# A change to a kernel

A Trainium2 kernel in raw Bass. Each change is traced through the code before it is run; then its result is given, and at the end why.

## The inputs

The reference program's inputs, by name, type and shape:

~~~text
L0_attn_x: float32 [8, 512, 256]
L0_attn_Wq: float32 [256, 1024]
L0_attn_Wk: float32 [256, 1024]
L0_attn_Wv: float32 [256, 1024]
L0_attn_W_pre_th: float32 [16, 16]
L0_attn_W_post_th: float32 [16, 16]
L0_attn_mem_k: float32 [16, 4, 64]
L0_attn_mem_v: float32 [16, 4, 64]
L0_attn_head_scale_params: float32 [1, 16, 1, 1]
L0_attn_Wg: float32 [256, 1024]
L0_attn_bg: float32 [1024]
L0_attn_Wo: float32 [1024, 256]
L0_ffn_cn_w1: float32 [256, 256]
L0_ffn_cn_b1: float32 [256]
L0_ffn_cn_w2: float32 [256, 128]
L0_ffn_cn_b2: float32 [128]
L0_ffn_cn_w3: float32 [128, 64]
L0_ffn_cn_b3: float32 [64]
L0_ffn_cn_w4: float32 [64, 1]
L0_ffn_cn_b4: float32 [1]
L0_ffn_gc_w1: float32 [256, 128]
L0_ffn_gc_b1: float32 [128]
L0_ffn_gc_w2: float32 [128, 64]
L0_ffn_gc_b2: float32 [64]
L0_ffn_gc_w3: float32 [64, 1]
L0_ffn_gc_b3: float32 [1]
L0_ffn_adaptive_range: float32 [1]
~~~

## The kernel

This version passes the check below. Parts that the changes do not touch are left out, as marked.

~~~python
import concourse.bass as bass
from concourse import mybir
import math
from contextlib import ExitStack
F32 = mybir.dt.float32
ALU = mybir.AluOpType
ACT = mybir.ActivationFunctionType
AX = mybir.AxisListType
B, N, D = 8, 512, 256
H, DH, MEM, TOPK = 16, 64, 4, 64
CYCLES = 3
P = 128
TPB = N // P
TILES = B * TPB
IG = 8
GPT = P // IG
GPB = N // IG
PAIRS = H // 2
HD = H * DH
# ... lines 20 to 61 left out
def ffn_phase(nc, tag, X, W, x_dram, out_dram, setup=None, ahead=(), reload=()):
    with ExitStack() as c:
# ... lines 64 to 108 left out
        NU = CYCLES * B
# ... lines 110 to 439 left out
class Setup:
    def __init__(self, nc, c, W, a, x1_dram):
# ... lines 442 to 461 left out
        self.mk = tmp("mk", [H * MEM, 2, DH])
        self.mk2 = tmp("mk2", [H * MEM, DH])
# ... lines 464 to 571 left out
    def build_attention(self, dve):
# ... lines 573 to 590 left out
        ts(self.spread2[:, :], self.spread2[:, :], QK_SCALE * QK_SCALE / DH, 1e-24, ALU.mult,
# ... lines 592 to 622 left out
def attention_phase(nc, W, token_weights, a, x_dram, out_dram, again):
    with ExitStack() as c:
# ... lines 625 to 638 left out
        qk = sb("qk", [P, 2, HD])
# ... lines 640 to 642 left out
        rn = sb("rn", [P, 2, H])
# ... lines 644 to 714 left out
        rn_ready = sem("rn_ready")
        qk_ready = sem("qk_ready")
# ... lines 717 to 722 left out
        NT, NG, NU = TILES, TILES * GPT, 2 * TILES
# ... lines 724 to 743 left out
        def values_at(t, g):
            if g == 14 and t % TPB in (1, 2):
                return ("v", t + 1)
            if g == 14 and t == NT - 1:
# ... lines 748 to 756 left out
        for t in range(NT):
            ahead = t + 1 < NT
# ... lines 759 to 787 left out
        before, last_use = {}, [0, 0]
# ... lines 789 to 800 left out
        def wait_read(eng, *u):
            eng.wait_ge(D_read, max(place[x] for x in u) + 1)
# ... lines 803 to 821 left out
        def _(sp):
            for t in range(XBUFS):
                sp.dma_start(xt[t][:, :], x_dram[t * P:(t + 1) * P, :]).then_inc(x_in[t], 16)
            for n in range(NG):
# ... lines 826 to 835 left out
                if t >= 0 and n % GPT == 6 and t + XBUFS < NT:
# ... lines 837 to 839 left out
            for t in range(NT - 3, NT):
                sp.wait_ge(x_added, t + 1)
                sp.dma_start(out_dram[t * P:(t + 1) * P, :], xt[t % XBUFS][:, :]).then_inc(x_out, 16)
            sp.wait_ge(x_out, 16 * NT)
        @block.tensor
        def _(pe):
# ... lines 846 to 875 left out
            def turn_qk(j, i, what):
                pe.wait_ge(qk_ready, 2 * j + i + 1)
                for half in range(2):
                    def emit():
                        for q in range(4):
                            lo = (4 * half + q) * P
                            last = nc.tensor.transpose(bankD[:, half, q * P:(q + 1) * P], qk[:, i, lo:lo + P],
# ... lines 883 to 932 left out
            def attend(u, pairs):
                t, hh = divmod(u, 2)
                if pairs[0] == 0:
# ... lines 936 to 939 left out
                    if hh:
                        wait_read(pe, ("w", t, 1) if t == NT - 1 else ("v", t + 1, 1))
# ... lines 942 to 944 left out
                for pair in pairs:
                    for jb in range(blocks):
                        for lo in range(2):
                            h = 2 * pair + lo
                            last = nc.tensor.matmul(bankM[64 * lo:64 * lo + 64, pair * HALF:(pair + 1) * HALF],
                                                    V[:, slot(t - blocks + 1 + jb), h * DH:(h + 1) * DH], PT[u % 2][:, jb, h, :],
                                                    start=jb == 0, stop=jb == blocks - 1, skip_group_check=True)
                    if hh:
                        for lo in range(2):
                            h = 2 * pair + lo
                            last = nc.tensor.matmul(
                                bankM[64 * lo:64 * lo + 64, (pair + 1) * HALF - IG:(pair + 1) * HALF],
                                V[:, slot(t + 1), h * DH:(h + 1) * DH], PTtail[:, h, :],
# ... lines 958 to 977 left out
            for n0 in range(0, NG + LAG, 2):
                t, g = divmod(n0, GPT)
                live, ahead = n0 < NG, t + 1 < NT
# ... lines 981 to 1024 left out
                if g == PROJECT_AT and 2 <= t < NT:
# ... lines 1026 to 1029 left out
            project(NT - 2)
            project(NT - 1)
# ... lines 1032 to 1034 left out
        def _(act):
# ... lines 1036 to 1040 left out
            def project_qk(j, i, what):
                if j:
                    act.wait_ge(D_full, place[f"{'qk'[i]}T", j - 1, 1] + 1)
                if 2 * j + i:
                    act.wait_ge(ssq_done, 2 * j + i)
                for half in range(2):
# ... lines 1047 to 1051 left out
                    act_use(act, (what, j, half), lambda: nc.scalar.copy(qk[:, i, cols], bankD[:, half, :]))
# ... lines 1053 to 1059 left out
            def memory_values(j):
# ... lines 1061 to 1063 left out
                with nc.allow_non_contiguous_dma("64 columns a head"):
                    act.dma_start(V[0:MEM, slot(j), :].rearrange("m (h d) -> m h d", d=DH),
# ... lines 1066 to 1148 left out
                    if t:
                        act.wait_ge(attended, 2 * t)
                    else:
                        act.wait_ge(tail_rows_zero, 1)
                    last = nc.scalar.copy(PTtail[0:MEM, :, :], bankT[0:MEM, 0:P].rearrange("p (h i) -> p h i", i=IG))
                last.then_inc(PT_out, 1)
            xT(0)
            project_qk(0, 0, "q")
            project_qk(0, 1, "k")
            qT(0)
            kT(0)
            for q in range(4):
                score(0, q)
            for n0 in range(0, NG + LAG, 2):
                t, g = divmod(n0, GPT)
                live, ahead = n0 < NG, t + 1 < NT
                if live:
                    evict(n0)
                    if g == 0 and ahead:
                        xT(t + 1)
                    if g == 2:
                        score(2 * t + 1, 0)
                    if g == 4:
                        score(2 * t + 1, 1)
                    if early_values(t, g):
                        values(t, "v")
                    if g == 6:
                        score(2 * t + 1, 3)
                    if g == 8 and ahead:
                        qT(t + 1)
                    if g == 12 and ahead:
                        score(2 * t + 2, 1)
                    if g == 14 and ahead:
                        score(2 * t + 2, 3)
                    evict(n0 + 1)
                for n in ranked_in(n0):
                    count_below(n)
                for n in ranked_in(n0 - 2):
                    count_sides(n)
                if n0 >= LAG:
                    out_PT(n0 - LAG)
                    out_PT(n0 + 1 - LAG)
                if live:
                    if g == 0 and ahead:
                        project_qk(t + 1, 0, "q")
                    if g == 2 and ahead:
                        project_qk(t + 1, 1, "k")
                    if g == 4:
                        score(2 * t + 1, 2)
                    if g == 8 and ahead:
                        kT(t + 1)
                    if g == 10 and ahead:
                        score(2 * t + 2, 0)
                    if g == 12 and ahead:
                        score(2 * t + 2, 2)
                    if g == gates_turn(t):
                        gates(t)
                    if values_at(t, g):
                        what, j = values_at(t, g)
                        values(j, what, P if what == "v" else MEM)
                    if g == 14 and t % TPB == 0:
                        memory_values(t)
                for n in (n0 - 2, n0 - 1):
                    if 0 <= n < NG:
                        exp(n)
            act.wait_ge(mem_in, 16 * B)
        @block.gpsimd
        def _(pool):
            def ln_rstd(j):
                pool.wait_ge(xn_stats, j + 1)
                nc.gpsimd.tensor_tensor(rstd[:, :], mv[:, 1:2], W.neghalf[:, 0:1], ALU.pow).then_inc(xn_rstd, 1)
            def copy_halo(j):
                dst = xnT[j % 2][:, :, 0:MEM]
                if j >= 2:
                    wait_read(pool, ("v", j - 2, 1))
                if j == 0:
                    nc.gpsimd.memset(dst, 0.0).then_inc(halo, 1)
                else:
                    wait_read(pool, ("xT", j - 1, 0))
                    nc.gpsimd.tensor_copy(dst, xnT[1 - j % 2][:, :, P:P + MEM]).then_inc(halo, 1)
# ... lines 1229 to 1239 stand in the diff
                nc.gpsimd.tensor_tensor(S[n % SBUFS][:, w - IG:w], S[n % SBUFS][:, w - IG:w], W.diagmask[:, :],
                                        ALU.add).then_inc(masked, 1)
            def threshold(ns):
                cols, steps = ring(ns), in_batch(ns)
                pool.wait_ge(below_done, ranked_upto(ns[-1]))
                nc.gpsimd.tensor_tensor(moved[:, cols], below[:, cols], W.aim_slope[:, steps],
                                        ALU.mult).then_inc(thr_moved, len(ns))
                pool.wait_ge(thr_moved, ranked_upto(ns[-1]))
                nc.gpsimd.tensor_tensor(minus_thr[:, cols], moved[:, cols], W.aim_base[:, steps],
                                        ALU.add).then_inc(thr_ready, len(ns))
            def sides(ns):
                cols = ring(ns)
                pool.wait_ge(signs_done, ranked_upto(ns[-1]))
                nc.gpsimd.tensor_tensor(side[:, cols], signs[:, cols], W.middle[:, in_batch(ns)],
                                        ALU.add).then_inc(side_done, len(ns))
                pool.wait_ge(side_done, ranked_upto(ns[-1]))
                nc.gpsimd.tensor_tensor(order[:, cols], side[:, cols], side[:, cols],
                                        ALU.mult).then_inc(order_done, len(ns))
            def scaled_mix(n):
                pool.wait_ge(E_ready, n + 1)
                if n >= RBUFS:
                    pool.wait_ge(turned, n - RBUFS + 1)
                nc.gpsimd.tensor_scalar(R[n % RBUFS][:, :], W.mixpost[:, :], rinv[:, col(n)], 1.0, ALU.mult,
                                        ALU.mult).then_inc(R_ready, 1)
            ln_rstd(0)
            copy_halo(0)
            nc.gpsimd.memset(PTtail[:, :, :], 0.0).then_inc(tail_rows_zero, 1)
            norm(0, 0)
            norm(0, 1)
            ln_rstd(1)
            for n0 in range(0, NG + LAG, 2):
                t, g = divmod(n0, GPT)
                live, ahead = n0 < NG, t + 1 < NT
                if 0 <= n0 - 2 < NG:
                    m = n0 - 2
                    pool.wait_ge(max_done, m + 2)
                    nc.gpsimd.tensor_scalar(nmax[:, ring((m, m + 1))], rmax[:, ring((m, m + 1))], -1.0, 1.0, ALU.mult,
                                            ALU.mult).then_inc(nmax_ready, 2)
                if live:
                    mask(n0)
                    mask(n0 + 1)
                if ranked_in(n0):
                    threshold(ranked_in(n0))
                if ranked_in(n0 - 2):
                    sides(ranked_in(n0 - 2))
                for n in (n0 - 4, n0 - 3):
                    if 0 <= n < NG:
                        scaled_mix(n)
                for m in (n0 - 2, n0 - 1):
                    if 0 <= m < NG and m % GPB < EBUFS:
                        if m >= EBUFS:
                            pool.wait_ge(turned, m - EBUFS + 1)
                        nc.gpsimd.memset(E[m % EBUFS][:, group_width(m):J], 0.0).then_inc(E_zero, 1)
                if live and ahead:
                    if g == 2:
                        copy_halo(t + 1)
                        norm(t + 1, 0)
                    if g == 4:
                        norm(t + 1, 1)
                if live and g == 8 and t + 2 < NT:
                    ln_rstd(t + 2)
        @block.vector
        def _(dve):
            done = [0]
            def step(ins):
                ins.then_inc(tk, 1)
                done[0] += 1
                return done[0]
            def chain(ins):
                dve.wait_ge(tk, step(ins))
            def ln_stats(j):
                if j:
                    dve.wait_ge(xn_ready, j)
                dve.wait_ge(x_in[j % XBUFS], 16 * (j // XBUFS + 1))
                chain(nc.vector.bn_stats(out=stats[:, :], in_=xt[j % XBUFS][:, :]))
                chain(nc.vector.bn_aggr(out=mv[:, :], in_=stats[:, :]))
                nc.vector.tensor_scalar(mv[:, 1:2], mv[:, 1:2], LN_EPS, None, ALU.add).then_inc(xn_stats, 1)
            def ln_apply(j):
                dve.wait_ge(xn_rstd, j + 1)
                if j:
                    dve.wait_ge(ssq_done, 2 * j)
                nc.vector.tensor_scalar(xn, xt[j % XBUFS][:, :], mv[:, 0:1], rstd[:, 0:1],
                                        ALU.subtract, ALU.mult).then_inc(xn_ready, 1)
            def squares(j, i):
                dve.wait_ge(sq_done, 2 * j + i + 1)
                if j:
# ... lines 1326 to 1331 stand in the diff
                dve.wait_ge(attended, u + 1)
                wait_read(dve, ("g", t, 1))
                gated_ = gate[t % GBUFS][:, :, cols]
                nc.vector.scalar_tensor_tensor(
                    out=gated_, in0=gated_, scalar=1.0,
                    in1=bankM[:, :].rearrange("p (q i) -> p q i", q=PAIRS), op0=ALU.add, op1=ALU.mult).then_inc(gated, 1)
            def residual(t):
                dve.wait_ge(projected, t + 1)
                x = xt[t % XBUFS][:, :]
                nc.vector.tensor_tensor(x, x, bankT[:, D:2 * D], ALU.add).then_inc(x_added, 1)
            def row_max(n):
                dve.wait_ge(masked, n + 1)
                if n >= RING:
                    dve.wait_ge(nmax_ready, n - RING + 1)
                row = S[n % SBUFS][:, 0:group_width(n)]
                if is_ranked(n):
                    dve.wait_ge(thr_ready, ranked_upto(n))
                    nc.vector.tensor_scalar(row, row, minus_thr[:, col(n)], None, ALU.add, ALU.max,
                                            accum_out=rmax[:, col(n)]).then_inc(max_done, 1)
                else:
                    nc.vector.reduce_max(rmax[:, col(n)], row, axis=AX.X).then_inc(max_done, 1)
            def is_split(n):
                return n % GPB >= SPLIT_FROM
            def candidates(n):
                return cand[:, n % GPB - SPLIT_FROM, :]
            def searched(n):
                return candidates(n) if is_split(n) else near[n % 2][:, 0:group_width(n)]
            def select_pair(n0):
                both = (n0, n0 + 1)
                ranked = ranked_in(n0)
                at = {}
                if ranked:
                    cols = ring(ranked)
                    dve.wait_ge(side_done, ranked_upto(ranked[-1]))
                    flipped = step(nc.vector.tensor_scalar(flip[:, cols], side[:, cols].bitcast(I32), 31, 0x7FFFFFFF,
                                                           ALU.arith_shift_right, ALU.bitwise_or))
                    dve.wait_ge(tk, flipped)
                    for n in ranked:
                        w = group_width(n)
                        at[n] = step(nc.vector.tensor_scalar(
                            near[n % 2][:, 0:w].bitcast(I32), S[n % SBUFS][:, 0:w].bitcast(I32), flip[:, col(n)], None,
                            ALU.bitwise_xor))
                    for n in ranked:
                        if is_split(n):
                            piece = group_width(n) // PARTS
                            dve.wait_ge(tk, at[n])
                            for i in range(PARTS):
                                at[n] = step(nc.vector.max(candidates(n)[:, 8 * i:8 * i + 8],
                                                           near[n % 2][:, i * piece:(i + 1) * piece]))
                    for n in ranked:
                        dve.wait_ge(tk, at[n])
                        at[n] = step(nc.vector.max(top[n % 2][:, 0:8], searched(n)))
                    for n in ranked:
                        rest = near[n % 2][:, 0:8 * PARTS] if is_split(n) else searched(n)
                        dve.wait_ge(tk, at[n])
                        at[n] = step(nc.vector.match_replace(out=rest, in_to_replace=top[n % 2][:, 0:8],
                                                             in_values=searched(n), imm_value=-FMAX))
                    for n in ranked:
                        rest = near[n % 2][:, 0:8 * PARTS] if is_split(n) else searched(n)
                        dve.wait_ge(tk, at[n])
                        at[n] = step(nc.vector.max(top[n % 2][:, 8:WINDOW], rest))
                if ranked:
                    dve.wait_ge(order_done, ranked_upto(ranked[-1]))
                    for n in ranked:
                        dve.wait_ge(tk, at[n])
                        nc.vector.scalar_tensor_tensor(
                            out=picked[n % 2][:, :], in0=W.iotaM[:, :], scalar=order[:, col(n)], in1=top[n % 2][:, :],
                            op0=ALU.is_equal, op1=ALU.mult,
                            accum_out=key[:, parity(n), n % GPB:n % GPB + 1]).then_inc(picked_done, 1)
                    dve.wait_ge(picked_done, ranked_upto(ranked[-1]))
                    limited = step(nc.vector.tensor_tensor(
                        limit[:, cols].bitcast(I32), key[:, parity(n0), in_batch(ranked)].bitcast(I32), flip[:, cols],
                        ALU.bitwise_xor))
                for n in both:
                    w = group_width(n)
                    dve.wait_ge(exp_done, n + 1)
                    if n >= RING:
                        dve.wait_ge(R_ready, n - RING + 1)
                    least = MASKED / 2
                    if n in ranked:
                        dve.wait_ge(tk, limited)
                        least = limit[:, col(n)]
                    at[n] = step(nc.vector.scalar_tensor_tensor(
                        out=E[n % EBUFS][:, 0:w], in0=S[n % SBUFS][:, 0:w], scalar=least, in1=E[n % EBUFS][:, 0:w],
                        op0=ALU.is_ge, op1=ALU.mult, accum_out=rsum[:, col(n)]))
                dve.wait_ge(tk, at[n0 + 1])
                nc.vector.reciprocal(rinv[:, ring(both)], rsum[:, ring(both)]).then_inc(E_ready, 2)
            def mark_batch(i):
                kept = key[:, i % 2, FIRST_TOP:GPB]
                split = key[:, i % 2, SPLIT_FROM:GPB].unsqueeze(2).to_broadcast([P, GPB - SPLIT_FROM, PARTS])
                nc.vector.scalar_tensor_tensor(
                    out=near[0][:, 0:PARTS * (GPB - SPLIT_FROM)].rearrange("p (n q) -> p n q", q=PARTS), in0=cand[:, :, 7:8 * PARTS:8], scalar=1.0, in1=split, op0=ALU.mult,
                    op1=ALU.is_le, accum_out=parts_ok[:, 0:1])
                chain(nc.vector.tensor_scalar(found[:, FIRST_TOP:GPB], kept, 0.0, None, ALU.is_gt, ALU.add,
                                              accum_out=worst[:, 0:1]))
                nc.vector.tensor_scalar(flag[:, i:i + 1], worst[:, 0:1], parts_ok[:, 0:1],
                                        GPB - FIRST_TOP + PARTS * (GPB - SPLIT_FROM) - 0.5, ALU.add,
                                        ALU.is_gt).then_inc(flagged, 1)
                dve.wait_ge(flagged, i + 1)
            mk = W.memkT[:, :, :].rearrange("p (q a) m -> p q a m", a=2)
            nc.vector.tensor_copy(KT[0:64, :, 0:MEM], mk[0:64, :, 0, :]).then_inc(kmem, 1)
            nc.vector.tensor_copy(KT[64:128, :, 0:MEM], mk[64:128, :, 1, :]).then_inc(kmem, 1)
            ln_stats(0)
# ... lines 1435 to 1440 stand in the diff
                row_max(n)
            squares(1, 0)
            squares(1, 1)
            for n0 in range(0, NG, 2):
                t, g = divmod(n0, GPT)
                if 2 <= n0 and n0 + 2 < NG:
                    row_max(n0 + 2)
                    row_max(n0 + 3)
                if g == 2 and t + 2 < NT:
                    ln_stats(t + 2)
                select_pair(n0)
                if g == 6 and t + 2 < NT:
                    ln_apply(t + 2)
                if g % 8 == 2 and t:
                    gate_half(2 * t - 2 + g // 8)
                if g == 14 and t + 2 < NT:
                    squares(t + 2, 0)
# ... lines 1458 to 1464 stand in the diff
            gate_half(NU - 1)
            residual(NT - 2)
            residual(NT - 1)
            dve.wait_ge(flag_sum, 1)
            nc.vector.tensor_scalar(again[:, :], bankB[0][:, 0:B], P - 0.5, None, ALU.is_lt).then_inc(tk, 1)
def redo_phase(nc, W, token_weights, a, x_dram, out_dram, again):
    with ExitStack() as c:
        def sb(name, shape):
            return c.enter_context(nc.sbuf_tensor(f"redo_{name}", shape, F32))
        Wq, Wk, Wv, Wg = token_weights
        KT = sb("KT", [P, PAIRS, J])
        V = sb("V", [P, TPB + 1, HD])
        xnT = [sb(f"xnT{i}", [P, 2, MEM + P]) for i in range(2)]
        Q = sb("Q", [P, GPT, PAIRS, 32])
        gate = [sb(f"gate{i}", [P, PAIRS, P]) for i in range(2)]
        xt = [sb(f"xt{i}", [P, D]) for i in range(TPB)]
        stats = sb("stats", [P, 6])
        mv = sb("mv", [P, 2])
        rstd = sb("rstd", [P, 1])
        qk = sb("qk", [P, 2, HD])
        qksq = sb("qksq", [P, HD])
        xn = qksq[:, 0:D]
        ssq = sb("ssq", [P, 2, H])
        rn = sb("rn", [P, 2, H])
        raw = [sb(f"raw{i}", [P, J]) for i in range(2)]
        S = [sb(f"S{i}", [P, J]) for i in range(REDO_SBUFS)]
        work = [sb(f"work{i}", [P, J]) for i in range(2)]
        top = [sb(f"top{i}", [P, TOPK]) for i in range(2)]
        nmax = sb("nmax", [P, 8])
        E = [sb(f"E{i}", [P, J]) for i in range(4)]
        rmax = sb("rmax", [P, 8])
        rsum = sb("rsum", [P, 8])
        rinv = sb("rinv", [P, 8])
        R = [sb(f"R{i}", [P, P]) for i in range(2)]
        PT = sb("PT", [P, TPB + 1, H, P])
        oT = sb("oT", [P, PAIRS, P])
        def bank(name):
            return c.enter_context(nc.psum_tensor(f"redo_{name}", [P, 512], F32))
        bankA = bank("bankA")
        bankB = [bank(f"bankB{i}") for i in range(2)]
        bankC = [bank(f"bankC{i}") for i in range(2)]
        bankD = [bank(f"bankD{i}") for i in range(2)]
        bankM = bank("bankM")
        LASTG = GPB - 1
        assert group_width(LASTG) - 512 == MEM and group_width(LASTG - 1) <= 512
        mixpre = sb("mixpre", [P, P])
        mixpost = sb("mixpost", [P, P])
        diagmask = sb("diagmask", [P, IG])
        own = sb("own", [P, IG])
        iota = sb("iota", [P, IG])
        rowi = sb("rowi", [P, IG])
        row = sb("row", [P, 1])
        wpre = sb("wpre", [P, H])
        wpost = sb("wpost", [P, H])
        counters = {}
        def body(mode, b):
            first = mode == "first"
            with ExitStack() as cs:
                def sem(name):
                    if name not in counters:
                        counters[name] = c.enter_context(nc.semaphore(f"redo_{name}"))
                    return counters[name]
                scored = sem("scored")
                raw_out = sem("raw_out")
                mixed = sem("mixed")
                S_out = sem("S_out")
                masked = sem("masked")
                top_first = sem("top_first")
                nmax_ready = sem("nmax_ready")
                exp_done = sem("exp_done")
                tail_zero = sem("tail_zero")
                E_ready = sem("E_ready")
                R_ready = sem("R_ready")
                turned = sem("turned")
                PT_out = sem("PT_out")
                PT_zero = sem("PT_zero")
                attended = sem("attended")
                gated = sem("gated")
                projected = sem("projected")
                x_added = sem("x_added")
# ... lines 1545 to 1555 left out
                rn_ready = sem("rn_ready")
                qk_ready = sem("qk_ready")
                halo = sem("halo")
                block = cs.enter_context(nc.Block())
                NT = 1 if first else TPB
                NG = NT * GPT
                D_uses = []
                for T in range(NT):
# ... lines 1564 to 1596 left out
                def wait_read(eng, j, *steps):
                    for step in steps:
                        eng.wait_ge(D_read[D_bank(j, step)], D_index(j, step)[1] + 1)
# ... lines 1600 to 1620 left out
                def dve_ssq(dve, j, i):
                    dve.wait_ge(sq_done, 2 * full(j) + i + 1)
                    if full(j):
                        dve.wait_ge(rn_ready, 2 * (full(j) - 1) + i + 1)
                    chain(dve, nc.vector.reduce_sum(ssq[:, i, :], qksq[:, :].rearrange("p (h d) -> p h d", d=DH),
# ... lines 1626 to 1641 left out
                def pool_norm(pool, j, i):
                    pool.wait_ge(ssq_done, 2 * full(j) + i + 1)
                    nc.gpsimd.tensor_tensor(rn[:, i, :], ssq[:, i, :], W.neghalf[:, 0:H], ALU.pow).then_inc(rn_ready, 1)
                    pool.wait_ge(rn_ready, 2 * full(j) + i + 1)
                    wait_read(pool, j, f"{'qk'[i]}0", f"{'qk'[i]}1")
                    v = qk[:, i, :].rearrange("p (h d) -> p h d", d=DH)
                    nc.gpsimd.tensor_tensor(v, v, rn[:, i, :].unsqueeze(2).to_broadcast([P, H, DH]),
                                            ALU.mult).then_inc(qk_ready, 1)
# ... lines 1650 to 1682 left out
                def pe_turn(pe, j, i, what):
                    pe.wait_ge(qk_ready, 2 * full(j) + i + 1)
                    for half in range(2):
                        def emit(d):
                            for q in range(4):
                                col = (2 * q + half) * P
                                last = nc.tensor.transpose(d[:, q * P:(q + 1) * P], qk[:, i, col:col + P], W.ident[:, :])
# ... lines 1690 to 1696 left out
                def act_qk(act, j, i, what):
                    if full(j):
                        act.wait_ge(D_full, D_index(j - 1, f"{'qk'[i]}T1")[0] + 1)
                    if 2 * full(j) + i:
                        act.wait_ge(ssq_done, 2 * full(j) + i)
                    for half in range(2):
# ... lines 1703 to 1707 left out
                        act_use(act, j, f"{what}{half}",
                                lambda d: nc.scalar.copy(qk[:, i, cols], d[:, :]), square)
# ... lines 1710 to 1748 left out
                def sync_memory(sp, j):
                    wait_read(sp, j, "v0", "v1")
                    sp.dma_start(V[0:MEM, 0, :].rearrange("m (h d) -> m h d", d=DH),
# ... lines 1752 to 1841 left out
                def pe_attend(pe, t):
# ... lines 1843 to 1850 left out
                    if t + 1 < NT:
                        wait_read(pe, t + 1, "kT0")
                    blocks = [(jb, P) for jb in range(t % TPB + 1)] + [(t % TPB + 1, MEM)]
                    for pair in range(PAIRS):
                        dst = bankM if pair < 4 else bankD[0]
                        for i, (jb, rows) in enumerate(blocks):
                            for lo in range(2):
                                h = 2 * pair + lo
                                last = nc.tensor.matmul(dst[64 * lo:64 * lo + 64, (pair % 4) * P:(pair % 4 + 1) * P],
                                                        V[0:rows, jb, h * DH:(h + 1) * DH], PT[0:rows, jb, h, :],
# ... lines 1861 to 1870 left out
                def _(pe):
                    pe_scores(pe, 0)
                    for n0 in range(0, NG + REDO_LAG, 2):
                        t, g = divmod(n0, GPT)
                        ahead = t + 1 < NT
# ... lines 1876 to 1911 left out
                    pe_project(pe, NT - 1)
# ... lines 1913 to 1949 left out
                def _(act):
                    act_raw(act, 0)
                    for n0 in range(0, NG + REDO_LAG, 2):
                        t, g = divmod(n0, GPT)
                        ahead = t + 1 < NT
# ... lines 1955 to 1989 left out
                def _(pool):
                    for n0 in range(0, NG + REDO_LAG, 2):
# ... lines 1992 to 2010 left out
                        ahead = t + 1 < NT
# ... lines 2012 to 2034 left out
                def _(sp):
# ... lines 2036 to 2039 left out
                    for t in range(NT):
# ... lines 2041 to 2044 left out
                        if t + TPB < NT:
                            sp.wait_ge(x_out, 16 * (t + 1))
                            sp.dma_start(xt[t % TPB][:, :], rows(x_dram, t + TPB)).then_inc(x_in[t % TPB], 16)
                    sp.wait_ge(x_out, 16 * NT)
                @block.vector
                def _(dve):
# ... lines 2051 to 2110 left out
                    for n0 in range(0, NG, 2):
                        t, g = divmod(n0, GPT)
                        ahead = t + 1 < NT
# ... lines 2114 to 2127 left out
                    gate_tile(NT - 1)
                    residual(NT - 1)
# ... lines 2130 to 2236 left out
~~~

## The check

Each version is built for the chip and then run in the instruction-level simulator with its race detector on. The run must end, and the outputs must be finite and agree with the reference within bounds. A version can fail by a data race, a semaphore race, a deadlock, NaN or inf, wrong values, a read of memory that it has not written, or a refusal by the build. The simulator fills memory that was never written with NaN and refuses most reads of bytes that still belong to an earlier tile.

## Change 1, to the kernel above

~~~diff
--- before.py
+++ after.py
@@ -1229,11 +1229,6 @@
             def norm(j, i):
                 pool.wait_ge(ssq_done, 2 * j + i + 1)
                 nc.gpsimd.tensor_tensor(rn[:, i, :], ssq[:, i, :], W.neghalf[:, 0:H], ALU.pow).then_inc(rn_ready, 1)
-                pool.wait_ge(rn_ready, 2 * j + i + 1)
-                wait_read(pool, ("qk"[i], j, 1))
-                v = qk[:, i, :].rearrange("p (h d) -> p h d", d=DH)
-                nc.gpsimd.tensor_tensor(v, v, rn[:, i, :].unsqueeze(2).to_broadcast([P, H, DH]),
-                                        ALU.mult).then_inc(qk_ready, 1)
             def mask(n):
                 w = group_width(n)
                 pool.wait_ge(S_out, n + 1)
@@ -1326,6 +1321,12 @@
                     dve.wait_ge(rn_ready, 2 * (j - 1) + i + 1)
                 chain(nc.vector.reduce_sum(ssq[:, i, :], qksq[:, :].rearrange("p (h d) -> p h d", d=DH), axis=AX.X))
                 nc.vector.tensor_scalar(ssq[:, i, :], ssq[:, i, :], 1e-24, None, ALU.max).then_inc(ssq_done, 1)
+            def norm_apply(j, i):
+                dve.wait_ge(rn_ready, 2 * j + i + 1)
+                wait_read(dve, ("qk"[i], j, 1))
+                v = qk[:, i, :].rearrange("p (h d) -> p h d", d=DH)
+                nc.vector.tensor_tensor(v, v, rn[:, i, :].unsqueeze(2).to_broadcast([P, H, DH]),
+                                        ALU.mult).then_inc(qk_ready, 1)
             def gate_half(u):
                 t, hh = divmod(u, 2)
                 cols = slice(HALF * hh, HALF * hh + HALF)
@@ -1435,12 +1436,16 @@
             ln_apply(0)
             squares(0, 0)
             squares(0, 1)
+            norm_apply(0, 0)
+            norm_apply(0, 1)
             ln_stats(1)
             ln_apply(1)
             for n in range(4):
                 row_max(n)
             squares(1, 0)
             squares(1, 1)
+            norm_apply(1, 0)
+            norm_apply(1, 1)
             for n0 in range(0, NG, 2):
                 t, g = divmod(n0, GPT)
                 if 2 <= n0 and n0 + 2 < NG:
@@ -1458,7 +1463,10 @@
                 if g == 6 and t >= 2:
                     residual(t - 2)
                 if g == 0 and t and t + 1 < NT:
+                    norm_apply(t + 1, 0)
                     squares(t + 1, 1)
+                if g == 2 and t and t + 1 < NT:
+                    norm_apply(t + 1, 1)
                 if (n0 + 2) % GPB == 0:
                     mark_batch(n0 // GPB)
             gate_half(NU - 2)
~~~

### Trace

1. The diff, hunk by hunk.
 - Pool `norm(j, i)`: loses `pool.wait_ge(rn_ready, ...)`, the `wait_read` on `("qk"[i], j, 1)`, and the in-place multiply of `qk[:, i, :]` by `rn[:, i, :]` with its `qk_ready` increment. It keeps the `ssq_done` wait, the `ALU.pow` into `rn` and the `rn_ready` increment.
 - New DVE helper `norm_apply(j, i)`: waits `rn_ready >= 2*j+i+1`, waits for the bankD read, multiplies `qk`, increments `qk_ready`.
 - DVE prologue: `norm_apply(0, 0)` and `(0, 1)` after `squares(0, 1)`; `norm_apply(1, 0)` and `(1, 1)` after `squares(1, 1)`, before the loop.
 - DVE loop: `norm_apply(t+1, 0)` at g == 0 before `squares(t+1, 1)`; `norm_apply(t+1, 1)` at g == 2; both for t >= 1 with a next tile.

2. Operand check. `nc.vector.tensor_tensor(v, v, rn...to_broadcast(...), ALU.mult)` has two SBUF inputs and an SBUF output. Both tensors are allocated `[P, ...]` over 128 partitions, so both inputs start in quadrant 0. The Trainium skill's VectorE page attaches its hang rule to two SBUF inputs that start in different quadrants, so that does not arise here. Nothing grows in SBUF.

3. Does the removed Pool work leave `rn` open to an early overwrite? Pool `norm(j+1, i)` writes `rn[:, i, :]`, which DVE `norm_apply(j, i)` reads. The chain is: `norm_apply(j, i)` completes and increments `qk_ready`; PE `turn_qk` has `pe.wait_ge(qk_ready, 2 * j + i + 1)` and fills bankD; ACT `project_qk(j+1, i)` has `act.wait_ge(D_full, place[f"{'qk'[i]}T", j - 1, 1] + 1)`, evaluated for its own j; its square leads to `sq_done`; DVE `squares(j+1, i)` has `dve.wait_ge(sq_done, ...)` and then increments `ssq_done`; Pool waits on that. Every link is a semaphore, and the overwrite follows the read.

4. Does `norm_apply` write `qk` while ACT still reads or writes it? It waits on the bankD read of `("qk"[i], j, 1)`, and the earlier `squares(j, i)` on the same DVE queue waited for `sq_done >= 2*j+i+1`. The square's own lines are left out. By the printed waits the ACT work for (j, i) is signalled before DVE reaches the multiply.

5. `norm_apply(0, 0)` and `(0, 1)` in the prologue. They need `rn_ready` 1 and 2. Pool's order is `ln_rstd(0)`, `copy_halo(0)`, the `PTtail` memset, `norm(0, 0)`, `norm(0, 1)`, `ln_rstd(1)`. The two norms need `ssq_done` 1 and 2, which DVE issued in `squares(0, 0)` and `squares(0, 1)` just before. Pool's `ln_rstd(1)` needs `xn_stats >= 2`, from `ln_stats(1)`, which DVE now issues after the two applies; Pool reaches that wait only after the norms. No cycle forms here.

6. `norm_apply(1, 0)`, needing `rn_ready >= 3`. Pool runs `norm(1, 0)` at n0 = 2 (t = 0, g = 2).
 - At n0 = 0 Pool issues `mask(0)` and `mask(1)`, which wait for ACT evictions through `S_out`.
 - At n0 = 2 it waits `max_done >= 2`. DVE has issued `row_max` 0 to 3 before `squares(1, 0)`, so that is met. Then come `mask(2)` and `mask(3)`.
 - `scaled_mix` is called for n = -2 and -1, which `0 <= n < NG` rejects. The E memsets for 0 and 1 carry a `turned` wait only when `m >= EBUFS`; that constant is left out.
 - Then come `copy_halo(1)` and `norm(1, 0)`.
 On the printed lines nothing up to there asks for `select_pair`, apart from that unprinted constant and the unprinted head of `mask`. This apply can be met.

7. `norm_apply(1, 1)`, needing `rn_ready >= 4`. The increments are `norm(0, 0)`, `norm(0, 1)`, `norm(1, 0)`, `norm(1, 1)`, one each, so only the fourth satisfies it. Pool calls `norm(t + 1, 1)` under `if g == 4`, that is at n0 = 4. What precedes it in that iteration?
 - `pool.wait_ge(max_done, m + 2)` with m = 2 asks for 4. The prologue's four `row_max` give 4.
 - `mask(4)` and `mask(5)` wait on `S_out` from ACT.
 - `for n in (n0 - 4, n0 - 3)` gives n = 0 and 1, both live, so `scaled_mix(0)` runs with `pool.wait_ge(E_ready, n + 1)`, asking for 1.
 Only after this loop and the E memsets does the text reach `if g == 4: norm(t + 1, 1)`.

8. Who increments `E_ready`? The last line of `select_pair`: `nc.vector.reciprocal(rinv[:, ring(both)], ...).then_inc(E_ready, 2)`. Its only printed call is `select_pair(n0)` inside DVE's `for n0 in range(0, NG, 2)`. DVE reaches that loop only past `norm_apply(1, 1)`. At that moment `E_ready` is 0.

9. The two queues close on each other. DVE is held at `dve.wait_ge(rn_ready, 4)` with `rn_ready` at 3 at most. Pool is held at `pool.wait_ge(E_ready, 1)` in `scaled_mix(0)`, if not at an earlier wait, and `norm(1, 1)` stands behind it. An engine takes its own instructions in program order, so neither gets past its wait. Could a different producer free either one? `norm` is the only printed incrementer of `rn_ready` in this phase and Pool its only caller; `squares` only waits on that semaphore. In the version before, DVE issued `squares(1, 1)` and went straight into the loop, so `select_pair(0)` could release `scaled_mix(0)`.

10. Steady state, for completeness. For t >= 1, `norm_apply(t+1, 0)` sits at g == 0 after `select_pair(16t)`. Pool's `norm(t+1, 0)` at g == 2 has before it `scaled_mix` of 16t-2 and 16t-1, already selected, and `max_done >= 16t+2`, already issued. At g == 2, `norm_apply(t+1, 1)` follows `select_pair(16t+2)`. Pool's `norm(t+1, 1)` at g == 4 needs `scaled_mix(16t)`, already selected, and `max_done >= 16t+4`, issued at DVE's n0 = 16t. These printed waits have their producers ahead of them. Only the prologue placement for tile 1 puts the apply before the first `select_pair`.

11. Weighing. Steps 2 to 6 give no earlier race or illegal operand. The cycle of steps 7 to 9 depends only on printed program order and counts, and holds on every schedule. The forecast is a deadlock: DVE in `norm_apply(1, 1)` waiting for `rn_ready` 4, and Pool in `scaled_mix(0)` waiting for `E_ready` 1.

Verdict before the run: it deadlocks (chance of passing: 2 in 100).

### Result

The version deadlocked.

~~~text
DeadlockException: Deadlock detected!
simulate(): machine quiescent with 22 timeline(s) still parked — deadlock:
  core 0 I-15353: parked on SemWait { wait: SyncWait { sync_type: semaphore, id: 171, ant_name: Some("turned"), wait_mode: sem_ge_imm, wait_value: Some(1), wait_reg: None }, receive_overhead_ns: 8 }
  core 0 I-1836: parked on SemWait { wait: SyncWait { sync_type: semaphore, id: 155, ant_name: Some("mixed"), wait_mode: sem_ge_imm, wait_value: Some(9), wait_reg: None }, receive_overhead_ns: 0 }
  core 0 I-24558: parked on SemWait { wait: SyncWait { sync_type: semaphore, id: 168, ant_name: Some("E_ready"), wait_mode: sem_ge_imm, wait_value: Some(1), wait_reg: None }, receive_overhead_ns: 35 }
[cut]
~~~

## Trying a fix

Steps 7 to 9 found it. `E_ready` at 1 matches the count asked by `scaled_mix(0)`, though the message names no engine and is cut before any `rn_ready` entry; `turned` 1 and `mixed` 9 are likely downstream. `norm_apply(1, 1)` must follow `select_pair(0)`.

~~~diff
--- before.py
+++ after.py
@@ -1446,5 +1446,4 @@
             squares(1, 1)
             norm_apply(1, 0)
-            norm_apply(1, 1)
             for n0 in range(0, NG, 2):
                 t, g = divmod(n0, GPT)
@@ -1466,5 +1465,5 @@
                     norm_apply(t + 1, 0)
                     squares(t + 1, 1)
-                if g == 2 and t and t + 1 < NT:
+                if g == 2 and t + 1 < NT:
                     norm_apply(t + 1, 1)
                 if (n0 + 2) % GPB == 0:
~~~

At n0 = 2 `norm_apply(1, 1)` follows `select_pair(0)` and `select_pair(2)`, so `E_ready` is 4 and Pool can reach `norm(1, 1)`; `row_max` has covered `max_done` 4. Each `qk_ready` count keeps one producer in the same order. The remaining risk is the left-out PE order: a turn of tile 1's `k`, or for later tiles an `attend` behind it, could be needed before g == 2 ends. That seems unlikely, because `kT` is read only at g == 8. Chance of passing: 86 in 100.

The patched version passed the check.

The pass confirms that the cycle is gone, and the prologue's `norm_apply(1, 0)` also ran to its end. The patch cures the fault by moving one call, keeps every `qk` multiply of `attention_phase` on DVE, and gives up only `norm_apply(1, 1)` ahead of the loop. That `turned` and `mixed` were downstream, and the forecast's reading of PE's turn and `attend` order, were guesses at left-out lines. The patched version was not run on a chip.

## Why change 1 failed

The deciding rule comes from the code: a wait whose only producer stands behind another engine's wait, which itself needs work that the waiting engine issues later on its own queue, is never met.

In the original kernel Pool multiplied `qk` itself, so DVE met no such wait before its loop.

A chip would hang too: the waits are real semaphore waits, and the Trainium skill's page on hangs names unsatisfiable semaphore waits as a cause (chip not run).

The trace in hindsight. Steps 7 to 9 decided it.

Step 6 is false in "the unprinted head of `mask`": the kernel prints `w = group_width(n)`, `pool.wait_ge(S_out, n + 1)` and its `tensor_tensor`, so `mask` is printed whole. The conclusion there stands, and the patched version, which keeps `norm_apply(1, 0)` before the loop, bears it out.

Step 4 rested on the left-out square. Step 6 left `EBUFS` open without need: for m of 0 and 1 the memset runs only under `m % GPB < EBUFS`, and `GPB` is 64, so its `turned` wait under `m >= EBUFS` cannot be reached there.

The last sentence of step 10 is false as worded: `norm_apply(0, 0)` and `norm_apply(0, 1)` also stand before the first `select_pair`; step 5 had found that these can be met.

The patched version keeps the in-loop applies for t >= 1, which step 10 cleared on the printed waits, so its run agrees with that reading under the check, along with the operand and overwrite readings of steps 2 and 3.

To carry over. When a step moves to another engine and gains a wait there, walk the producing engine's queue up to the increment that meets it, and check that nothing on the way waits for work the consuming engine issues only after the new wait, prologue calls included.
